# A change to a kernel

A Trainium2 kernel in Tile for eight cores. Each change is traced through the code before it is run; then its result is given, and at the end why.

## The inputs

From the reference program:

~~~python
kernel_name = 'mk_hybrid_d1_jaxref_r4_1b2991'
~~~

The reference program's inputs, by name, type and shape, before any split over the cores:

~~~text
L0_attn_a_x: bfloat16 [2, 1024, 1024]
L0_attn_a_w_attn: bfloat16 [3072, 1024]
L0_attn_a_w_proj: bfloat16 [1024, 1024]
L0_attn_a_adapter_wte: bfloat16 [10, 1024]
L0_attn_a_gating: bfloat16 [1]
L0_attn_b_Wqk_w: bfloat16 [256, 1024]
L0_attn_b_Wqk_b: bfloat16 [256]
L0_attn_b_Wv_w: bfloat16 [128, 1024]
L0_attn_b_Wv_b: bfloat16 [128]
L0_attn_b_Wo_w: bfloat16 [1024, 128]
L0_attn_b_Wo_b: bfloat16 [1024]
L0_ffn_W_base: bfloat16 [1024, 1024]
L0_ffn_b_base: bfloat16 [1024]
L0_ffn_W_router: bfloat16 [8, 1024]
L0_ffn_b_router: bfloat16 [8]
L0_ffn_lora_A: bfloat16 [8, 1024, 16]
L0_ffn_lora_B: bfloat16 [8, 16, 1024]
~~~

## The kernel

This version passes the check below.

~~~python
import numpy as np
from concourse import bass, mybir
from concourse.kernels.custom_comms.operand import DstId, remote_transfer
from concourse.libnrt import (
    PhysicalAddress,
    get_dma_mask_from_physical,
    logical_to_physical_core_id,
)
F32, BF, F16 = mybir.dt.float32, mybir.dt.bfloat16, mybir.dt.float16
AF = mybir.ActivationFunctionType
ALU = mybir.AluOpType
AX = mybir.AxisListType.X
POOL = mybir.EngineType.Pool
ARMS = 256
THRESH = 115200.0
ALL = [list(range(8))]
def input_shard_spec():
    return {"L0_attn_a_x": ("core_a", None, None)}
def _phys(arm, rank):
    lg = arm.logical % 128
    return logical_to_physical_core_id(
        lg - lg % 8 + rank, arm.node_id_4 & 1, trn_type="TRN2"
    )
def _mask(src, dst, taken, want):
    free = get_dma_mask_from_physical(src, dst) & ~taken
    mine = [e for e in range(16) if free >> e & 1][:want]
    assert len(mine) == want, (src, dst, hex(free))
    return sum(1 << e for e in mine)
def _send(dst_phys, engines, sem, src, dst):
    pa = PhysicalAddress.from_phys(dst_phys)
    return remote_transfer(
        dst_ids=[DstId(rid=pa.rid, pnc=pa.pnc)],
        dma_engine_mask=engines,
        remote_sem=sem,
        src=src,
        dst=dst,
    )
def _consts():
    ident = np.eye(128, dtype=np.float32)
    rot = np.zeros((128, 128), np.float32)
    for m in range(128):
        if m % 32 < 16:
            rot[m + 16, m] = -1.0
        else:
            rot[m - 16, m] = 1.0
    theta = 1.0 / 10000.0 ** (np.arange(0, 32, 2, dtype=np.float32) / 32)
    ang = np.arange(1024, dtype=np.float32)[None, :] * theta[np.arange(128) % 16][:, None]
    blk = (np.arange(128)[:, None] // 32 == np.arange(128)[None, :] // 32)
    onesrow = np.zeros((128, 128), np.float32)
    onesrow[::32] = 1.0
    c16 = np.concatenate([ident, rot, blk.astype(np.float32), onesrow, np.cos(ang), np.sin(ang)], 1)
    inv = np.tile(1.0 / np.arange(1, 9, dtype=np.float32), (128, 1))
    c32 = np.concatenate([ident, np.ones((128, 128), np.float32), inv], 1)
    return c16.astype(np.float16), c32.astype(np.float32)
def kernel(tc, ins, outs):
    nc = tc.nc
    I = {k.replace("L0_", ""): v for k, v in ins.items()}
    out = outs[0]
    c16n, c32n = _consts()
    c16d = nc.inline_tensor(c16n, name="c16")
    c32d = nc.inline_tensor(c32n, name="c32")
    mm = nc.tensor.matmul
    V, S, G, P = nc.vector, nc.scalar, nc.gpsimd, nc.tensor
    pid = nc.partition_id()
    grp = pid % 4
    x = I["attn_a_x"]
    from contextlib import ExitStack
    with ExitStack() as es:
        sb = es.enter_context(tc.sbuf_pool(name="sb", bufs=1))
        psum = {}
        def open_psum(name, nx=8):
            psum["nx"] = nx
            if "es" in psum:
                psum["es"].close()
            psum["es"] = ExitStack()
            psum["pool"] = psum["es"].enter_context(tc.psum_pool(name=name, bufs=1, reuse_waits="tile"))
        open_psum("psa")
        es.callback(lambda: psum["es"].close())
        es1 = ExitStack()
        s1 = es1.enter_context(tc.sbuf_pool(name="s1", bufs=1))
        wk = es1.enter_context(tc.sbuf_pool(name="wk1", bufs=2))
        def T(shape, dt, name):
            return sb.tile(shape, dt, name=name)
        def T1(shape, dt, name):
            return s1.tile(shape, dt, name=name)
        def W(shape, dt, tag, bufs=2):
            return wk.tile(shape, dt, name=tag, tag=tag, bufs=bufs)
        def PA(shape=(128, 512), dt=F32):
            return psum["pool"].tile(list(shape), dt, name="A", tag="A", bufs=2)
        def PB(shape=(128, 512), dt=F32):
            return psum["pool"].tile(list(shape), dt, name="B", tag="B", bufs=2)
        def PX(shape=(128, 512), dt=F32):
            return psum["pool"].tile(list(shape), dt, name="X", tag="X", bufs=psum["nx"])
        def PS():
            return psum["pool"].tile([128, 1024], F32, name="S", tag="S", bufs=2)
        c16 = T([128, 512], F16, "c16s")
        cs16 = T1([128, 2048], F16, "cs16")
        c32 = T([128, c32n.shape[1]], F32, "c32s")
        ident, rot = c16[:, 0:128], c16[:, 128:256]
        blk, onesr16 = c16[:, 256:384], c16[:, 384:512]
        cos, sin = cs16[:, 0:1024], cs16[:, 1024:2048]
        ident32, ones32, invk = c32[:, 0:128], c32[:, 128:256], c32[:, 256:264]
        hTa = T1([128, 8, 1024], F16, "hTa")
        waT = T1([128, 8, 768], BF, "waT")
        wan = s1.tile([128, 3, 2, 1024], BF, name="wan", tag="wan")
        xnn = [sb.tile([128, 4, 1024], BF, name=f"xn{h}", tag=f"xn{h}") for h in range(2)]
        xn = [xnn[t // 4][:, t % 4, :] for t in range(8)]
        wa = I["attn_a_w_attn"].rearrange("(s r) c -> s r c", s=3)
        xt_src = x[0]
        SY = nc.sync
        def load_x(t):
            SY.dma_start(out=xn[t], in_=xt_src[t * 128:(t + 1) * 128, :])
        def load_w(s):
            SY.dma_start(out=wan[:, s], in_=wa[s, bass.ds(grp * 256, 256), :].rearrange("(t p) c -> p t c", p=128))
        SY.dma_start(out=c16[:], in_=c16d[:, 0:512])
        load_x(0)
        load_x(1)
        load_x(2)
        load_w(1)
        load_x(3)
        load_w(0)
        SY.dma_start(out=cs16[:], in_=c16d[:, 512:2560])
        load_w(2)
        for t in range(4, 8):
            load_x(t)
        S.preload_act_table_set("natural_log_exp_and_others")
        wte = T1([10, 1024], BF, "wte")
        wr = T([8, 1024], BF, "wr")
        nc.sync.dma_start(out=wte[:], in_=I["attn_a_adapter_wte"][:, :])
        nc.sync.dma_start(out=wr[:], in_=I["ffn_W_router"][:, :])
        gat = T([128, 1], BF, "gat")
        nc.sync.dma_start(out=c32[:], in_=c32d[:, :])
        nc.sync.dma_start(out=gat[:], in_=I["attn_a_gating"][:].rearrange("(o n) -> o n", o=1).to_broadcast([128, 1]))
        wpT = sb.tile([128, 8, 1024], BF, name="wpT", tag="wpf")
        sb0 = sb
        wbT = T([128, 8, 1024], BF, "wbT")
        wqkr = T([128, 8, 256], BF, "wqkr")
        wvr = T([128, 8, 128], BF, "wvr")
        nc.sync.dma_start_transpose(out=wqkr[:], in_=I["attn_b_Wqk_w"][:, :])
        nc.sync.dma_start_transpose(out=wvr[:], in_=I["attn_b_Wv_w"][:, :])
        woN = T([128, 8, 128], BF, "woN")
        nc.sync.dma_start(out=woN[:], in_=I["attn_b_Wo_w"].rearrange("(t p) c -> p t c", p=128))
        bqk = T([1, 256], BF, "bqk")
        nc.sync.dma_start(out=bqk[:], in_=I["attn_b_Wqk_b"].rearrange("(o n) -> o n", o=1))
        bv = T([1, 128], BF, "bv")
        nc.sync.dma_start(out=bv[:], in_=I["attn_b_Wv_b"].rearrange("(o n) -> o n", o=1))
        nc.sync.dma_start_transpose(out=wpT[:], in_=I["attn_a_w_proj"][:, :])
        nc.sync.dma_start_transpose(out=wbT[:], in_=I["ffn_W_base"][:, :])
        xo = T([128, 2, 1024], BF, "xo")
        nc.sync.dma_start(
            out=xo[:], in_=x[0, bass.ds(grp * 256, 256), :].rearrange("(t p) c -> p t c", p=128)
        )
        lA = T([128, 8, 8, 16], BF, "lA")
        for c in range(8):
            nc.sync.dma_start(
                out=lA[:, c], in_=I["ffn_lora_A"][:, c * 128:(c + 1) * 128, :].rearrange("e p r -> p e r")
            )
        lB = T([128, 1024], BF, "lB")
        nc.sync.dma_start(out=lB[:], in_=I["ffn_lora_B"].rearrange("e r o -> (e r) o"))
        bb = T([128, 1024], BF, "bb")
        nc.sync.dma_start(out=bb[:], in_=I["ffn_b_base"].rearrange("(o n) -> o n", o=1).to_broadcast([128, 1024]))
        wob = T([128, 1024], BF, "wob")
        nc.sync.dma_start(out=wob[:], in_=I["attn_b_Wo_b"].rearrange("(o n) -> o n", o=1).to_broadcast([128, 1024]))
        brt = T([128, 8], BF, "brt")
        nc.sync.dma_start(out=brt[:], in_=I["ffn_b_router"].rearrange("(o n) -> o n", o=1).to_broadcast([128, 8]))
        identb = T([128, 128], BF, "identb")
        V.tensor_copy(identb[:], ident)
        blkf = T([128, 128], F32, "blkf")
        V.tensor_copy(blkf[:], blk)
        den_m = T([128, 1], F32, "den_m")
        V.tensor_reduce(den_m[:], ident.rearrange("p (j n) -> p j n", n=32)[:, :, 16], AX, ALU.add)
        id256 = T([128, 128], BF, "id256")
        V.tensor_scalar(id256[:], ident, 1.0 / 256.0, None, ALU.mult)
        onesrow = T([128, 128], BF, "onesrow")
        V.tensor_copy(onesrow[:], onesr16)
        oneb = T([128, 128], BF, "oneb")
        V.memset(oneb[:], 1.0)
        blk4 = T1([128, 32], BF, "blk4")
        V.tensor_copy(blk4[:], blk[:, 0:128:4])
        one1 = T([1, 256], BF, "one1")
        V.memset(one1[:], 1.0)
        eps = T([128, 1], F32, "eps")
        V.memset(eps[:], 1e-5)
        def rsqrt_eps(dst, var):
            S.activation(dst, var, AF.Ln, bias=eps[:])
            S.activation(dst, dst, AF.Exp, scale=-0.5)
        def bn(src, dst):
            st = W([128, 2, 6], F32, "bnst", 4)
            V.bn_stats(st[:, 0, :], src[:, 0:512])
            V.bn_stats(st[:, 1, :], src[:, 512:1024])
            V.bn_aggr(dst, st[:].rearrange("p a b -> p (a b)"))
        hhs, rss, mvs = {}, {}, {}
        def xstat(*ts):
            sts = []
            for n, t in enumerate(ts):
                st = W([128, 2, 6], F32, "bnst", 4)
                sts.append(st)
                mvs[t] = W([128, 2], F32, "mv1", 4)
                V.bn_stats(st[:, 0, :], xn[t][:, 0:512])
                if n:
                    xrstd(ts[n - 1], sts[n - 1])
                V.bn_stats(st[:, 1, :], xn[t][:, 512:1024])
            return lambda: xrstd(ts[-1], sts[-1])
        def xrstd(t, st):
            V.bn_aggr(mvs[t][:], st[:].rearrange("p a b -> p (a b)"))
            rss[t] = W([128, 1], F32, "rs1", 4)
            rsqrt_eps(rss[t][:], mvs[t][:, 1:2])
        def xnorm(t):
            hhs[t] = W([128, 1024], F16, "hh", 2)
            V.tensor_scalar(hhs[t][:], xn[t], mvs[t][:, 0:1], rss[t][:], ALU.subtract, ALU.mult)
        def xtr(t, evac, alloc):
            p = alloc((128, 1024), F16)
            for c in range(8):
                P.transpose(p[:, c * 128:(c + 1) * 128], hhs[t][:, c * 128:(c + 1) * 128], ident)
            evac(hTa[:, :, t * 128:(t + 1) * 128], p[:].rearrange("p (c n) -> p c n", c=8))
        def wtile(s, t, evac):
            p = (PA if s == 2 else PB)((128, 1024), BF)
            for c in range(8):
                P.transpose(p[:, c * 128:(c + 1) * 128], wan[:, s, t, c * 128:(c + 1) * 128], identb[:])
            col = s * 256 + t * 128
            evac(waT[:, :, col:col + 128], p[:].rearrange("p (c n) -> p c n", c=8))
        qT = T1([128, 2, 1024], F16, "qT")
        kT = T1([128, 2, 1024], F16, "kT")
        vv = T1([128, 8, 256], F16, "vv")
        qkp, qkb = {}, {}
        def qk_mm(h, which, i, half):
            col = which * 256 + i * 128
            cs = slice(512 * h, 512 * h + 512)
            key = (h, which, i)
            if half == 0:
                qkp[key] = PB()
            p = qkp[key]
            for c in range(4 * half, 4 * half + 4):
                mm(p[:], waT[:, c, col:col + 128], hTa[:, c, cs], start=(c == 0), stop=(c == 7))
            if half == 1:
                qkb[key] = W([128, 512], F16, "qb")
                (S.copy, V.tensor_copy)[h](qkb[key][:], p[:])
        def qk_rot(h, which, i):
            cs = slice(512 * h, 512 * h + 512)
            p, qb = qkp[h, which, i], qkb[h, which, i]
            mm(p[:], rot, qb[:], start=True, stop=True)
            t1 = W([128, 512], F16, "t1")
            V.tensor_tensor(t1[:], qb[:], cos[:, cs], ALU.mult)
            t2 = W([128, 512], F16, "t2")
            V.tensor_tensor(t2[:], p[:], sin[:, cs], ALU.mult)
            dst = (qT, kT)[which]
            V.tensor_tensor(dst[:, i, cs], t1[:], t2[:], ALU.add)
        def vproj(t):
            p = PB()
            ts = slice(t * 128, t * 128 + 128)
            for c in range(8):
                mm(p[:, 0:256], hTa[:, c, ts], waT[:, c, 512:768], start=(c == 0), stop=(c == 7))
            V.tensor_copy(vv[:, t, :], p[:, 0:256])
        wteT = T1([128, 8, 128], BF, "wteT")
        pas2 = [T1([128, 32, 32], F16, f"pa{h}") for h in range(2)]
        for z in (wteT, *pas2):
            G.memset(z[:], 0.0)
        EN = mybir.EngineType
        es.enter_context(tc.manual_schedule(engines={EN.PE, EN.Activation, EN.DVE, EN.Pool}))
        e1 = xstat(0, 1)
        xnorm(0)
        e1()
        e2 = xstat(2)
        xnorm(1)
        e2()
        xtr(0, S.copy, PA)
        xtr(1, S.copy, PA)
        wtile(1, 0, S.copy)
        e3 = xstat(3)
        xnorm(2)
        e3()
        wtile(1, 1, V.tensor_copy)
        xtr(2, S.copy, PA)
        xnorm(3)
        wtile(0, 0, V.tensor_copy)
        xtr(3, S.copy, PA)
        wtile(0, 1, V.tensor_copy)
        for half in range(2):
            qk_mm(0, 1, 0, half)
        for half in range(2):
            qk_mm(0, 0, 0, half)
        wtile(2, 0, V.tensor_copy)
        qk_rot(0, 1, 0)
        wtile(2, 1, S.copy)
        qk_rot(0, 0, 0)
        vproj(0)
        vproj(1)
        wrT = T([128, 8, 8], BF, "wrT")
        akb = T([128, 2, 128], F16, "akb")
        avb = T([128, 2, 128], F16, "avb")
        def adapter_kv():
            p = PB((128, 1024), BF)
            for c in range(8):
                P.transpose(p[:, c * 16:c * 16 + 10], wte[:, c * 128:(c + 1) * 128], identb[0:10, 0:10])
                P.transpose(p[:, 256 + c * 8:256 + c * 8 + 8], wr[:, c * 128:(c + 1) * 128], identb[0:8, 0:8])
            pv = p[:, 0:128].rearrange("p (c n) -> p c n", c=8)
            for j in range(4):
                V.tensor_copy(wteT[:, :, 32 * j:32 * j + 10], pv[:, :, 0:10])
            V.tensor_copy(wrT[:], p[:, 256:320].rearrange("p (c n) -> p c n", c=8))
        def adapter_k():
            for i in range(2):
                p = PB()
                for c in range(8):
                    mm(p[:, 0:128], waT[:, c, 256 + i * 128:384 + i * 128], wteT[:, c, :], start=(c == 0), stop=(c == 7))
                V.tensor_tensor(akb[:, i, :], p[:, 0:128], blk, ALU.mult)
        def adapter_v():
            p = PB()
            for c in range(8):
                mm(p[:, 0:256], wteT[:, c, :], waT[:, c, 512:768], start=(c == 0), stop=(c == 7))
            for i in range(2):
                V.tensor_tensor(avb[:, i, :], p[:, i * 128:(i + 1) * 128], blk, ALU.mult)
        ya = T1([128, 2, 1024], F16, "ya")
        ad = {}
        def adapter1(h):
            pa = pas2[h]
            sa = PB()
            for u in range(4):
                q0 = (4 * h + u) * 128
                for i in range(2):
                    mm(sa[:, (u * 2 + i) * 40:(u * 2 + i + 1) * 40], qT[:, i, q0:q0 + 128],
                       akb[:, i, :].rearrange("p (j n) -> p j n", n=32)[:, :, 0:10], start=True, stop=True)
            sv = sa[:, 0:320].rearrange("p (g n) -> p g n", n=10)
            mx = W([128, 32], F32, "amx", 1)
            V.tensor_reduce(mx[:], sv, AX, ALU.max)
            sx = W([128, 32, 10], F32, "asx", 1)
            V.tensor_tensor(sx[:], sv, mx[:].rearrange("p (g o) -> p g o", o=1).to_broadcast([128, 32, 10]), ALU.subtract)
            ex = W([128, 32, 10], F32, "aex", 2)
            S.activation(ex[:], sx[:], AF.Exp, scale=1.0 / 32.0)
            ad[h] = pa, ex
        def adapter2(h):
            pa, ex = ad[h]
            sm = W([128, 32], F32, "asm", 1)
            V.tensor_reduce(sm[:], ex[:], AX, ALU.add)
            rc = W([128, 32], F32, "arc", 1)
            V.reciprocal(rc[:], sm[:])
            rg = W([128, 32], F32, "arg", 1)
            V.tensor_scalar(rg[:], rc[:], gat[:, 0:1], None, ALU.mult)
            V.tensor_tensor(pa[:, :, 0:10], ex[:], rg[:].rearrange("p (g o) -> p g o", o=1).to_broadcast([128, 32, 10]), ALU.mult)
        def adapter3(h):
            pa, ex = ad[h]
            pat = PB((128, 1024), F16)
            for u in range(4):
                for i in range(2):
                    g0 = (u * 2 + i) * 4
                    P.transpose(pat[:, i * 512 + u * 128:i * 512 + (u + 1) * 128],
                                pa[:, g0:g0 + 4, :].rearrange("p g n -> p (g n)"), ident)
            pas = W([128, 1024], F16, "pas", 1)
            V.tensor_copy(pas[:], pat[:])
            ad[h] = pas
        def adapter4(h):
            pas = ad[h]
            for i in range(2):
                p = PB()
                mm(p[:], avb[:, i, :], pas[:, i * 512:(i + 1) * 512], start=True, stop=True)
                V.tensor_copy(ya[:, i, h * 512:(h + 1) * 512], p[:])
        yT = T([128, 4, 2, 256], F16, "yT")
        yA = T([128, 8, 256], F16, "yA")
        kvA = T([128, 4, 1024], F16, "kvA")
        def slow_tiles():
            slow = s1.tile([128, 6144], BF, name="slow", tag="wan")
            mwide, mrow = slow[:, 0:1920], slow[:, 3072:5120].rearrange("p (i q) -> p i q", i=2)
            mt = slow[:, 2048:3072].rearrange("p (t n) -> p t n", t=8)
            G.memset(mwide, 0.0)
            G.affine_select(
                mwide, mwide, pattern=[[-1, 1920]], compare_op=ALU.is_ge, fill=-1e30,
                base=896, channel_multiplier=1,
            )
            G.memset(mt, 0.0)
            return mwide, mt, T1([128, 16, 4], F32, "mxa"), mrow
        def max_pass(i, mwide, mt, mxa, mrow):
            for qt in range(8):
                L = (qt + 1) * 128
                for j in range(4):
                    r = slice(32 * j, 32 * j + 32)
                    s = PS()
                    for k0 in range(0, L, 512):
                        n = min(512, L - k0)
                        mm(s[:, k0:k0 + n], qT[r, i, qt * 128:qt * 128 + 128], kT[r, i, k0:k0 + n],
                           start=True, stop=True)
                    dm = W([128, 1024], BF, "dm", 2)
                    V.tensor_tensor_reduce(
                        dm[:, 0:L], s[:, 0:L], mwide[:, 896 - 128 * qt:896 - 128 * qt + L], 1.0, -1e30,
                        ALU.add, ALU.max, mxa[:, i * 8 + qt, j:j + 1],
                    )
            V.tensor_scalar(mt.rearrange("p t (j n) -> p t j n", n=32)[:, :, :, 0], mxa[:, i * 8:i * 8 + 8, :],
                            -1.0, None, ALU.mult)
            pt = PA((128, 1024), BF)
            for qt in range(8):
                P.transpose(pt[:, qt * 128:qt * 128 + 128], mt[:, qt, :], identb[:])
            V.tensor_copy(mrow[:, i, :], pt[:])
        def attn(i, Q, mrow):
            yp, dp = PA(), PA()
            nkb = 4 * Q + 4
            for kb in range(nkb):
                q0 = max(512 * Q, 128 * kb)
                w = 512 * (Q + 1) - q0
                o = q0 - 512 * Q
                ks = slice(kb * 128, kb * 128 + 128)
                pts = []
                for jj in range(2):
                    s = PS()
                    for j2 in range(2):
                        j = 2 * jj + j2
                        r = slice(32 * j, 32 * j + 32)
                        mm(s[:, j2 * 512:j2 * 512 + w], kT[r, i, ks], qT[r, i, q0:q0 + w], start=True, stop=False)
                        mm(s[:, j2 * 512:j2 * 512 + w], onesrow[r, :], mrow[r, i, q0:q0 + w], start=False, stop=True)
                    pt = W([128, 2, 512], BF, "pt", 7)
                    S.activation(pt[:, :, 0:w], s[:].rearrange("p (j q) -> p j q", j=2)[:, :, 0:w], AF.Exp,
                                 scale=float(32 ** -0.5))
                    if q0 == 128 * kb:
                        G.affine_select(pt[:, :, 0:128], pt[:, :, 0:128], pattern=[[0, 2], [1, 128]],
                                        compare_op=ALU.is_ge, fill=0.0, base=0, channel_multiplier=-1)
                    pts.append(pt)
                for lhs_ones, acc in ((False, yp), (True, dp)):
                    for j in range(4):
                        r = slice(32 * j, 32 * j + 32)
                        l = oneb[:, 0:32] if lhs_ones else vv[:, kb, i * 128 + 32 * j:i * 128 + 32 * j + 32]
                        mm(acc[r, o:512], l, pts[j // 2][:, j % 2, 0:w], start=(kb == 0), stop=(kb == nkb - 1))
            rc = W([128, 512], F32, "rc", 1)
            V.reciprocal(rc[:], dp[:])
            yn = W([128, 512], F32, "ys", 1)
            V.tensor_tensor(yn[:], yp[:], rc[:], ALU.mult)
            cs = slice(512 * Q, 512 * Q + 512)
            G.tensor_tensor(yT[:, 2 * Q:2 * Q + 2, i, :], yn[:].rearrange("p (d q) -> p d q", d=2),
                            ya[:, i, cs].rearrange("p (d q) -> p d q", d=2), ALU.add)
        def attn_fast(i, Q, fill, prev=None):
            nkb = 4 * Q + 4
            acc = []
            todo = []
            def av(kb, pts, o, w):
                for n in range(2):
                    for j in range(4):
                        vc = i * 128 + 32 * j
                        l = oneb[:, 0:32] if n else vv[:, kb, vc:vc + 32]
                        mm(acc[n][32 * j:32 * j + 32, o:512], l, pts[j // 2][:, j % 2, 0:w],
                           start=(kb == 0), stop=(kb == nkb - 1))
            for kb in range(nkb):
                q0 = max(512 * Q, 128 * kb)
                w = 512 * (Q + 1) - q0
                pts = []
                for jj in range(2):
                    s = PS()
                    for j2 in range(2):
                        r = slice(64 * jj + 32 * j2, 64 * jj + 32 * j2 + 32)
                        mm(s[:, j2 * 512:j2 * 512 + w], kT[r, i, kb * 128:kb * 128 + 128], qT[r, i, q0:q0 + w],
                           start=True, stop=True)
                    pt = W([128, 2, 512], BF, "pt", 7)
                    S.activation(pt[:, :, 0:w], s[:].rearrange("p (j q) -> p j q", j=2)[:, :, 0:w], AF.Exp,
                                 scale=float(32 ** -0.5))
                    if q0 == 128 * kb:
                        G.affine_select(pt[:, :, 0:128], pt[:, :, 0:128], pattern=[[0, 2], [1, 128]],
                                        compare_op=ALU.is_ge, fill=0.0, base=0, channel_multiplier=-1)
                    pts.append(pt)
                fill()
                fill()
                if kb == 0:
                    if prev:
                        prev()
                    acc += [PA(), PA()]
                    yp, dp = acc
                todo.append((kb, pts, q0 - 512 * Q, w))
                if len(todo) > 2:
                    av(*todo.pop(0))
            while todo:
                av(*todo.pop(0))
            yv = yT[:, 2 * Q:2 * Q + 2, i, :]
            def add_adapter(d=None):
                if d is None:
                    V.tensor_tensor(yv, yv, ya[:, i, 512 * Q:512 * Q + 512].rearrange("p (d q) -> p d q", d=2), ALU.add)
                else:
                    q0 = 512 * Q + 256 * d
                    V.tensor_tensor(yv[:, d], yv[:, d], ya[:, i, q0:q0 + 256], ALU.add)
            def unit_end(final=False):
                rc = W([128, 512], F32, "rc", 1)
                for d in range(2) if final else (None,):
                    qs = slice(0, 512) if d is None else slice(256 * d, 256 * d + 256)
                    S.activation(rc[:, qs], dp[:, qs], AF.Ln)
                    S.activation(rc[:, qs], rc[:, qs], AF.Exp, scale=-1.0)
                    if final:
                        V.tensor_tensor(yv[:, d], yp[:, qs], rc[:, qs], ALU.mult)
                        add_adapter(d)
                    else:
                        V.tensor_tensor(yv, yp[:].rearrange("p (d q) -> p d q", d=2), rc[:].rearrange("p (d q) -> p d q", d=2), ALU.mult)
            return unit_end, add_adapter
        woP = s1.tile([128, 8, 256], BF, name="woP", tag="wan")
        wqk2 = sb.tile([128, 2, 8, 8, 32], BF, name="wqk2", tag="xn0")
        wvo = sb.tile([128, 4096], BF, name="wvo", tag="xn1")
        wq2, wk2 = wqk2[:, 0], wqk2[:, 1]
        wv2 = wvo[:, 0:2048].rearrange("p (c h e) -> p c h e", c=8, h=8)
        woT = wvo[:, 2048:4096].rearrange("p (i o) -> p i o", i=2)
        bias2 = T([1, 3, 8, 32], BF, "bias2")
        def prep_wo():
            G.memset(woP[:], 0.0)
            G.tensor_copy(woP[:].rearrange("p t (h e) -> p t h e", e=32)[:, :, :, 0:16],
                          woN[:].rearrange("p t (h e) -> p t h e", e=16))
        def prep_woT(i):
            p = PB((128, 1024), BF)
            for t in range(8):
                P.transpose(p[:, t * 128:(t + 1) * 128], woP[:, t, i * 128:(i + 1) * 128], identb[:])
            V.tensor_copy(woT[:, i, :], p[:])
        def prep_qk(n):
            raw = wqkr[:].rearrange("p c (h e two) -> p (c h) e two", e=16, two=2)
            w2 = (wq2, wk2)[n]
            G.memset(w2, 0.0)
            G.tensor_copy(w2.rearrange("p c h e -> p (c h) e")[:, :, 0:16], raw[:, :, :, n])
        def prep_v():
            G.memset(wvo[:, 0:2048], 0.0)
            G.tensor_copy(wv2.rearrange("p c h e -> p (c h) e")[:, :, 0:16],
                          wvr[:].rearrange("p c (h e) -> p (c h) e", e=16))
        def prep_b():
            G.memset(bias2[:], 0.0)
            for n in range(2):
                G.tensor_copy(bias2[0:1, n, :, 0:16], bqk[0:1, :].rearrange("p (h e two) -> p h e two", e=16, two=2)[:, :, :, n])
            G.memset(bias2[0:1, 1:3, :, 16:17], -256.0)
            G.memset(bias2[0:1, 2, :, 16:17], 1.0)
            G.tensor_copy(bias2[0:1, 2, :, 0:16], bv[0:1, :].rearrange("p (h e) -> p h e", e=16))
        nmx = W([128, 2], F32, "nmx", 1)
        okf = T1([1, 1], mybir.dt.int32, "okf")
        sqs = {}
        def norm_sq(h):
            cs = slice(512 * h, 512 * h + 512)
            for n, m in enumerate((qT, kT)):
                sqs[h, n] = W([128, 2, 512], BF, "sq", 2)
                V.tensor_tensor(sqs[h, n][:], m[:, :, cs], m[:, :, cs], ALU.mult)
        def norm_max(h):
            p = PB()
            for n in range(4):
                mm(p[32 * n:32 * n + 32, :], blk4[:], sqs[h, n // 2][:, n % 2, :], start=True, stop=True)
            V.tensor_reduce(nmx[:, h:h + 1], p[:], AX, ALU.max)
        nm1 = W([128, 1], F32, "nm1", 1)
        def bound1():
            V.tensor_tensor(nm1[:], nmx[:, 0:1], nmx[:, 1:2], ALU.max)
        def bound2():
            p = PB()
            mm(p[0:1, 0:128], nm1[:], ident32, start=True, stop=True)
            nr = W([1, 128], F32, "nr", 1)
            V.tensor_copy(nr[:], p[0:1, 0:128])
            npr = W([1, 64], F32, "npr", 1)
            V.tensor_tensor(npr[:], nr[:, 0:64], nr[:, 64:128], ALU.mult)
            nx = W([1, 1], F32, "nx", 1)
            V.tensor_reduce(nx[:], npr[:], AX, ALU.max)
            V.tensor_scalar(okf[:], nx[:], THRESH, None, ALU.is_le)
        L = lambda f, *a: (lambda: f(*a))
        work = []
        def fill():
            if work:
                work.pop(0)()
        def drain():
            while work:
                work.pop(0)()
        evac4 = (V.tensor_copy, PB)
        def seq(*fs):
            return lambda: [f() for f in fs]
        def qkm(*a):
            return seq(L(qk_mm, *a, 0), L(qk_mm, *a, 1))
        def xst(t):
            xstat(t)()
        adds = []
        def unit(i, Q, prev):
            end, add = attn_fast(i, Q, fill, prev)
            adds.append(add)
            drain()
            return end
        work += [seq(L(vproj, 2), L(xst, 4)), seq(L(vproj, 3), L(xnorm, 4)), seq(qkm(0, 1, 1), L(xst, 5)),
                 seq(L(xtr, 4, *evac4), L(xnorm, 5)), seq(qkm(0, 0, 1), L(xst, 6)),
                 seq(L(qk_rot, 0, 1, 1), L(xtr, 5, *evac4)), L(xnorm, 6), seq(L(qk_rot, 0, 0, 1), L(xst, 7))]
        end = unit(0, 0, None)
        work += [seq(L(xtr, 6, *evac4), L(xnorm, 7)), L(vproj, 4), seq(L(vproj, 5), L(xtr, 7, *evac4)), L(vproj, 6), qkm(1, 0, 0),
                 qkm(1, 1, 0), seq(L(qk_rot, 1, 0, 0), L(vproj, 7)), L(qk_rot, 1, 1, 0)]
        end = unit(1, 0, end)
        nop = lambda: None
        work += [L(prep_wo), qkm(1, 0, 1), L(prep_qk, 1), qkm(1, 1, 1), seq(L(qk_rot, 1, 0, 1), L(prep_qk, 0)), L(qk_rot, 1, 1, 1),
                 L(adapter_kv), L(norm_sq, 0), L(adapter_k), L(adapter_v), L(norm_max, 0), L(adapter1, 0), nop, L(adapter2, 0), nop, L(adapter3, 0)]
        end = unit(0, 1, end)
        ec = ExitStack()
        cc = ec.enter_context(tc.collective(replica_groups=ALL, shared_outs=[yA[:], kvA[:]], sems=2, alternate_barrier_sems=True))
        work += [L(prep_b), seq(L(adapter4, 0), L(norm_sq, 1)), L(prep_v), L(adapter1, 1), seq(L(norm_max, 1), L(bound1)), adds[0],
                 L(adapter2, 1), L(bound2), adds[1], L(adapter3, 1), L(prep_woT, 0), L(adapter4, 1), L(prep_woT, 1), adds[2]]
        end = unit(1, 1, end)
        end(True)
        ok = nc.values_load(okf[:], min_val=0, max_val=1)
        with tc.If(ok == 0):
            st = slow_tiles()
            for i in range(2):
                max_pass(i, *st)
                for Q in range(2):
                    attn(i, Q, st[3])
        for arm in tc.SwitchCoreId([POOL], n=ARMS):
            me = arm.logical % 8
            g, ch = me % 4, me - me % 4
            src = _phys(arm, me)
            taken, tr = 0, []
            for d in range(4):
                dst = _phys(arm, ch + d)
                m = _mask(src, dst, taken, 4)
                taken |= m
                tr.append(_send(dst, m, cc.sems[0].sem, yT[:, d], yA[:, 2 * g:2 * g + 2, :]))
            cc.remote_dma_fused(tr)
        cc.wait_inc(cc.sems[0], 16, acquire=[yA[:]])
        es1.close()
        sb = es.enter_context(tc.sbuf_pool(name="s2", bufs=1, reuse_waits="tile"))
        wk = es.enter_context(tc.sbuf_pool(name="wk2", bufs=2, reuse_waits="tile"))
        def half(o):
            return slice(512 * o, 512 * o + 512)
        class Ln:
            def __init__(self, x, t):
                self.x, self.t = x[:, t, :], t
                self.st = W([128, 2, 6], F32, "bnst", 4)
            def stat(self, o):
                V.bn_stats(self.st[:, o, :], self.x[:, half(o)])
            def rstd(self):
                self.rstd1()
                self.rstd2()
            def rstd1(self):
                self.m2 = W([128, 2], F32, "m2", 2)
                self.rs = W([128, 1], F32, "rs", 2)
                self.nmr = W([128, 1], F32, "nmr", 2)
                V.bn_aggr(self.m2[:], self.st[:].rearrange("p a b -> p (a b)"))
                rsqrt_eps(self.rs[:], self.m2[:, 1:2])
            def rstd2(self):
                V.scalar_tensor_tensor(self.nmr[:], self.m2[:, 0:1], -1.0, self.rs[:], ALU.mult, ALU.mult)
            def norm(self, nv=640):
                self.h = W([128, 1024], F16, "h", 2)
                V.tensor_scalar(self.h[:, 0:nv], self.x[:, 0:nv], self.m2[:, 0:1], self.rs[:], ALU.subtract, ALU.mult)
                if nv < 1024:
                    S.activation(self.h[:, 640:1024], self.x[:, 640:1024], AF.Identity, bias=self.nmr[:], scale=self.rs[:])
            def tr(self, hT, second=S.copy):
                ts = slice(self.t * 128, self.t * 128 + 128)
                for o, cp in ((0, V.tensor_copy), (1, second)):
                    p = PX((128, 512), F16)
                    for c in range(4):
                        cc_ = slice((4 * o + c) * 128, (4 * o + c + 1) * 128)
                        P.transpose(p[:, c * 128:(c + 1) * 128], self.h[:, cc_], ident)
                    cp(hT[:, 4 * o:4 * o + 4, ts], p[:].rearrange("p (c n) -> p c n", c=4))
        class Ffn:
            def __init__(self, mmx, resid, xmid, xout):
                self.mmx, self.resid, self.xmid, self.xout = mmx, resid, xmid, xout
                self.hT = W([128, 8, 256], F16, "hT", 2)
                self.ln = [Ln(xmid, t) for t in range(2)]
                self.px, self.m, self.wx, self.hw, self.pb, self.xb = {}, {}, {}, {}, {}, {}
            def x(self, t, o):
                self.px[t, o] = PX()
                self.mmx(t, o, self.px[t, o][:])
            def xev(self, t, o, bias=True):
                V.tensor_tensor(self.xmid[:, t, half(o)], self.px[t, o][:], self.resid(t, o), ALU.add)
                if o == 1 and bias:
                    self.addb(t)
            def addb(self, t):
                if True:
                    self.xb[t] = W([128, 1024], F32, "xb", 2)
                    G.tensor_tensor(self.xb[t][:], self.xmid[:, t, :], bb[:], ALU.add)
            def proj(self, t):
                ts = slice(t * 128, t * 128 + 128)
                self.m[t] = m = PX()
                for c in range(8):
                    mm(m[:, 0:8], self.hT[:, c, ts], wrT[:, c, :], start=(c == 0), stop=(c == 7))
                for c in range(8):
                    mm(m[:, 128:256], lA[:, c].rearrange("p e r -> p (e r)"), self.hT[:, c, ts], start=(c == 0), stop=(c == 7))
            def router_steps(self, t):
                z = W([128, 8], F32, "z", 2)
                V.tensor_tensor(z[:], self.m[t][:, 0:8], brt[:], ALU.add)
                yield
                zs = W([128, 8], F32, "zs", 2)
                V.max(zs[:], z[:])
                yield
                cu = W([128, 8], F32, "cu", 2)
                V.tensor_tensor_scan(cu[:], ones32[:, 0:8], zs[:], 0.0, ALU.mult, ALU.add)
                yield
                tk = W([128, 8], F32, "tk", 2)
                V.scalar_tensor_tensor(tk[:], cu[:], -1.0, invk, ALU.add, ALU.mult)
                yield
                nt = W([128, 1], F32, "nt", 2)
                V.tensor_reduce(nt[:], tk[:], AX, ALU.max, negate=True)
                yield
                self.wx[t] = wx = W([128, 8, 16], F16, "wx", 2)
                V.tensor_scalar(wx[:], z[:].rearrange("p (e o) -> p e o", o=1).to_broadcast([128, 8, 16]), nt[:], 0.0,
                                ALU.add, ALU.max)
                yield
            def router(self, t):
                list(self.router_steps(t))
            def lora(self, t):
                m = self.m[t]
                mm(m[:, 256:384], self.wx[t][:].rearrange("p e r -> p (e r)"), ident, start=True, stop=True)
                wxT = W([128, 128], F32, "wxT", 2)
                S.copy(wxT[:], m[:, 256:384])
                self.hw[t] = W([128, 128], F16, "hw", 2)
                V.tensor_tensor(self.hw[t][:], m[:, 128:256], wxT[:], ALU.mult)
            def base(self, t, o, alloc=PX, cr=(0, 8)):
                if cr[0] == 0:
                    self.pb[t, o] = alloc()[:, 0:512]
                ts = slice(t * 128, t * 128 + 128)
                for c in range(*cr):
                    mm(self.pb[t, o], self.hT[:, c, ts], wbT[:, c, half(o)], start=(c == 0), stop=False)
            def out(self, t, o):
                mm(self.pb[t, o], self.hw[t][:], lB[:, half(o)], start=False, stop=True)
                V.tensor_tensor(self.xout(t, o), self.pb[t, o], self.xb[t][:, half(o)], ALU.add)
            def front_x(self):
                f, l0 = self, self.ln[0]
                f.x(0, 0)
                f.xev(0, 0)
                f.x(0, 1)
                l0.stat(0)
                f.xev(0, 1)
                l0.stat(1)
            def front_y(self, early=False):
                f, (l0, l1) = self, self.ln
                f.x(1, 0)
                f.xev(1, 0)
                if not early:
                    l0.rstd()
                f.x(1, 1)
                if not early:
                    l0.norm()
                l1.stat(0)
                if not early:
                    l0.tr(f.hT)
                f.xev(1, 1)
                l1.stat(1)
                f.proj(0)
                l1.rstd()
                f.base(0, 0)
                l1.norm()
                f.router(0)
                l1.tr(f.hT)
                f.lora(0)
                f.base(0, 1)
                f.out(0, 0)
        x1 = sb.tile([128, 2, 1024], F32, name="x1", tag="x13")
        x2 = T([128, 2, 1024], F32, "x2")
        def proj_a(t, o, p):
            for c in range(8):
                mm(p, yA[:, c, t * 128:(t + 1) * 128], wpT[:, c, half(o)], start=(c == 0), stop=(c == 7))
        open_psum("psd")
        f = Ffn(proj_a, lambda t, o: xo[:, t, half(o)], x1, lambda t, o: x2[:, t, half(o)])
        f.front_x()
        f.front_y()
        n2 = [Ln(x2, t) for t in range(2)]
        x2b = [W([128, 1024], F32, "xb", 2) for _ in range(2)]
        hT = W([128, 8, 256], F16, "hT", 2)
        q2 = T([128, 2, 256], F16, "q2")
        q2m = T([128, 2, 256], F16, "q2m")
        kv = T([128, 1024], F16, "kv")
        pkv = {}
        def qk2(n, w2, t0, nt, dst):
            if n not in pkv:
                pkv[n] = PX()
            p = pkv[n][:].rearrange("p (i q) -> p i q", i=2)
            ts = slice(t0 * 128, (t0 + nt) * 128)
            for i in range(2):
                for c in range(8):
                    mm(p[:, i, ts], w2[:, c, 4 * i:4 * i + 4, :].rearrange("p h e -> p (h e)"), hT[:, c, ts], start=(c == 0), stop=False)
                mm(p[:, i, ts], bias2[0:1, n, 4 * i:4 * i + 4, :].rearrange("p h e -> p (h e)"), one1[0:1, 0:128 * nt],
                   start=False, stop=True)
            S.copy(dst.rearrange("p (i q) -> p i q", i=2)[:, :, ts], p[:, :, ts])
        def v2(t):
            if 2 not in pkv:
                pkv[2] = PX()
            p = pkv[2][:, t * 256:(t + 1) * 256]
            for c in range(8):
                mm(p, hT[:, c, t * 128:(t + 1) * 128], wv2[:, c].rearrange("p h e -> p (h e)"), start=(c == 0), stop=False)
            mm(p, one1[0:1, 0:128], bias2[0:1, 2].rearrange("p h e -> p (h e)"), start=False, stop=True)
            V.tensor_copy(kv[:, 512 + t * 256:512 + (t + 1) * 256], p)
        def add_wob(t):
            G.tensor_tensor(x2b[t][:], x2[:, t, :], wob[:], ALU.add)
        n2[0].stat(0)
        f.proj(1)
        f.out(0, 1)
        f.router(1)
        n2[0].stat(1)
        f.base(1, 0)
        n2[0].rstd()
        n2[0].norm()
        f.lora(1)
        n2[0].tr(hT)
        f.out(1, 0)
        n2[1].stat(0)
        f.base(1, 1)
        f.out(1, 1)
        n2[1].stat(1)
        n2[1].rstd()
        qk2(1, wk2, 0, 1, kv[:, 0:512])
        v2(0)
        n2[1].norm()
        n2[1].tr(hT)
        qk2(1, wk2, 1, 1, kv[:, 0:512])
        v2(1)
        for arm in tc.SwitchCoreId([POOL], n=ARMS):
            me = arm.logical % 8
            g, ch = me % 4, me - me % 4
            src = _phys(arm, me)
            taken, tr = 0, []
            for d in range(4):
                dst = _phys(arm, ch + d)
                m = _mask(src, dst, taken, 4)
                taken |= m
                tr.append(_send(dst, m, cc.sems[1].sem, kv[:, :], kvA[:, (g - d) % 4, :]))
            cc.remote_dma_fused(tr)
        for t in range(2):
            add_wob(t)
        for i in range(2):
            p = PX()
            for c in range(8):
                mm(p[:, 0:256], wq2[:, c, 4 * i:4 * i + 4, :].rearrange("p h e -> p (h e)"), hT[:, c, :], start=(c == 0), stop=False)
            mm(p[:, 0:256], bias2[0:1, 0, 4 * i:4 * i + 4, :].rearrange("p h e -> p (h e)"), one1[:], start=False, stop=True)
            S.copy(q2[:, i, :], p[:, 0:256])
        open_psum("psb", 3)
        mxb = T([128, 4, 4, 3], F32, "mxb")
        mtb = T([128, 4, 128], BF, "mtb")
        V.memset(mtb[:], 0.0)
        y2 = T([128, 2, 256], F16, "y2")
        kk4 = kvA[:].rearrange("p k (i n) -> p k i n", n=256)
        order = [(0, 0), (1, 0), (0, 1), (1, 1)]
        mps = {}
        def mpm(g, n):
            i, t = order[g]
            mps[g, n] = ps2 = [PX(), PX()]
            w = 512 if n < 2 else 256
            for u in range(2):
                j = 2 * (n % 2) + u
                r = slice(32 * j, 32 * j + 32)
                mm(ps2[u][:, 0:w], q2[r, i, t * 128:t * 128 + 128], kk4[r, 1:3, i, :] if n < 2 else kk4[r, 3, i, :],
                   start=True, stop=True)
        def mpr(g, n, *us):
            w = 512 if n < 2 else 256
            for u in us or (0, 1):
                V.tensor_reduce(mxb[:, g, 2 * (n % 2) + u, n // 2:n // 2 + 1], mps[g, n][u][:, 0:w], AX, ALU.max)
        def mpair(g, n):
            mpm(g, n)
            mpr(g, n)
        ows = {}
        def own(i, jj, red=True):
            ows[i, jj] = ps2 = [PX(), PX()]
            for t in range(2):
                for u in range(2):
                    r = slice(64 * jj + 32 * u, 64 * jj + 32 * u + 32)
                    mm(ps2[u][:, t * 256:t * 256 + 256], q2[r, i, t * 128:t * 128 + 128], kv[r, i * 256:i * 256 + 256],
                       start=True, stop=True)
            if red:
                ownr(i, jj, 0, 1)
        def ownr(i, jj, *us):
            for u in us:
                V.tensor_reduce(mxb[:, i:4:2, 2 * jj + u, 2], ows[i, jj][u][:].rearrange("p (t n) -> p t n", t=2), AX, ALU.max)
        own(0, 0)
        own(0, 1)
        own(1, 0)
        cc.wait_inc(cc.sems[1], 16, acquire=[kvA[:]])
        ec.close()
        fin = [sb0.tile([128, 8, 512], BF, name="fin0", tag="wpf"), T([128, 8, 512], BF, "fin1"),
               T([128, 8, 512], BF, "fin2"), sb0.tile([128, 8, 512], BF, name="fin3", tag="xn0")]
        ov = out.rearrange("b (g t p) c -> t p (b g) c", g=4, p=128)
        cc = es.enter_context(tc.collective(replica_groups=ALL, shared_outs=[q[:] for q in fin], sems=4, alternate_barrier_sems=True))
        x3 = sb.tile([128, 2, 1024], F32, name="x3", tag="x13")
        x4 = [T([128, 512], BF, f"x4{n}") for n in range(4)]
        def mfin1(g):
            V.tensor_reduce(mtb[:, g, :].rearrange("p (j n) -> p j n", n=32)[:, :, 16], mxb[:, g], AX, ALU.max)
        mf = {}
        def mfm(g):
            mf[g] = PX()
            mm(mf[g][:, 0:128], mtb[:, g, :], id256[:], start=True, stop=True)
        def mfa(g):
            i, t = order[g]
            ts = slice(t * 128, t * 128 + 128)
            V.tensor_tensor(q2m[:, i, ts], mf[g][:, 0:128], q2[:, i, ts], ALU.add)
        accs, epts, rcs = {}, {}, {}
        def es_(g, hf, jj):
            i, t = order[g]
            s = PS()
            for b4 in range(4):
                kk, tt = 2 * hf + b4 // 2, b4 % 2
                for j2 in range(2):
                    r = slice(64 * jj + 32 * j2, 64 * jj + 32 * j2 + 32)
                    c0 = j2 * 512 + b4 * 128
                    mm(s[:, c0:c0 + 128], kvA[r, kk, i * 256 + tt * 128:i * 256 + tt * 128 + 128], q2m[r, i, t * 128:t * 128 + 128],
                       start=True, stop=True)
            pt = W([128, 2, 512], BF, "pt", 6)
            S.activation(pt[:].rearrange("p a b -> p (a b)"), s[:], AF.Exp)
            epts[g, hf, jj] = pt
        def eav(g, hf):
            i, t = order[g]
            if hf == 0:
                accs[g] = psum["pool"].tile([128, 256], F32, name="acc", tag="acc", bufs=1)
            a = accs[g]
            for n in range(2 if g == 3 else 1):
                for b4 in range(4):
                    kk, tt = 2 * hf + b4 // 2, b4 % 2
                    for j in range(4):
                        vo = 512 + tt * 256 + i * 128 + 32 * j
                        l = oneb[:, 0:32] if n else kvA[:, kk, vo:vo + 32]
                        mm(a[32 * j:32 * j + 32, 128 * n:128 * n + 128], l, epts[g, hf, j // 2][:, j % 2, b4 * 128:b4 * 128 + 128],
                           start=(hf == 0 and b4 == 0 and n == 0), stop=(hf == 1 and b4 == 3 and (n == 1 or g < 3)))
        dns = {}
        def edn(g):
            dns[g] = W([128, 128], F32, "dn", 2)
            S.activation(dns[g][:], accs[g][:, 0:128], AF.Copy, scale=den_m[:, 0:1])
        def efin1(g):
            p = PX()
            mm(p[:, 0:128], blkf[:], dns[g][:], start=True, stop=True)
            rc = W([128, 128], F32, "rc", 2)
            S.activation(rc[:], p[:, 0:128], AF.Ln)
            S.activation(rc[:], rc[:], AF.Exp, scale=-1.0)
            rcs[g] = rc
        def efin2(g):
            i, t = order[g]
            V.scalar_tensor_tensor(y2[:, i, t * 128:t * 128 + 128], accs[g][:, 0:128], float(128 ** -0.5), rcs[g][:], ALU.mult, ALU.mult)
        def proj_b(t, o, p):
            for i in range(2):
                mm(p, y2[:, i, t * 128:(t + 1) * 128], woT[:, i, half(o)], start=(i == 0), stop=(i == 1))
        def ship(n, t, cs):
            for arm in tc.SwitchCoreId([POOL], n=ARMS):
                me = arm.logical % 8
                src, dst = _phys(arm, me), _phys(arm, 0)
                if me:
                    cc.remote_dma_fused([_send(dst, get_dma_mask_from_physical(src, dst), cc.sems[n].sem, x4[n][:], fin[n][:, me, :])])
                else:
                    if n == 0:
                        cc.wait_entry_barrier(synchronizes=[fin[0][:]])
                    cnt = sum(bin(get_dma_mask_from_physical(_phys(arm, r), dst)).count("1") for r in range(1, 8))
                    cc.wait_inc(cc.sems[n], cnt, acquire=[fin[n][:]])
            with tc.If(pid == 0):
                nc.sync.dma_start(out=ov[t][:, 0, cs], in_=x4[n][:])
                for a, b in ((1, 4), (4, 8)):
                    nc.sync.dma_start(out=ov[t][:, a:b, cs], in_=fin[n][:, a:b, :])
        f = Ffn(proj_b, lambda t, o: x2b[t][:, half(o)], x3, lambda t, o: x4[2 * t + o][:])
        l0, l1 = f.ln
        for n in range(4):
            mpair(0, n)
        own(1, 1, False)
        mfin1(0)
        ownr(1, 1, 0)
        mfm(0)
        mfa(0)
        ownr(1, 1, 1)
        es_(0, 0, 0)
        mpair(1, 0)
        es_(0, 0, 1)
        mpair(1, 1)
        mpm(1, 2)
        es_(0, 1, 0)
        mpr(1, 2)
        mpair(1, 3)
        mfin1(1)
        es_(0, 1, 1)
        mpm(2, 0)
        mpr(2, 0, 0)
        eav(0, 0)
        mfm(1)
        mfa(1)
        mpr(2, 0, 1)
        es_(1, 0, 0)
        for g in (1, 2):
            mpair(g + 1, 1)
            eav(g - 1, 1)
            edn(g - 1)
            es_(g, 0, 1)
            mpair(g + 1, 2)
            mpair(g + 1, 3)
            mfin1(g + 1)
            efin1(g - 1)
            es_(g, 1, 0)
            if g == 1:
                mpm(3, 0)
                mpr(3, 0, 0)
            es_(g, 1, 1)
            mfm(g + 1)
            efin2(g - 1)
            mfa(g + 1)
            if g == 1:
                mpr(3, 0, 1)
            eav(g, 0)
            es_(g + 1, 0, 0)
        eav(2, 1)
        edn(2)
        es_(3, 0, 1)
        f.x(0, 0)
        f.xev(0, 0)
        efin1(2)
        efin2(2)
        es_(3, 1, 0)
        f.x(0, 1)
        l0.stat(0)
        es_(3, 1, 1)
        f.xev(0, 1)
        l0.stat(1)
        eav(3, 0)
        l0.rstd1()
        l0.norm(1024)
        eav(3, 1)
        rc = W([128, 128], F32, "rc", 2)
        S.activation(rc[:], accs[3][:, 128:256], AF.Ln)
        S.activation(rc[:], rc[:], AF.Exp, scale=-1.0)
        rcs[3] = rc
        l0.tr(f.hT)
        efin2(3)
        f.x(1, 0)
        f.x(1, 1)
        f.proj(0)
        r = f.router_steps(0)
        f.xev(1, 0)
        l1.stat(0)
        f.xev(1, 1, False)
        next(r)
        l1.stat(1)
        next(r)
        l1.rstd1()
        next(r)
        next(r)
        next(r)
        next(r)
        f.base(0, 0, PS)
        f.lora(0)
        l1.rstd2()
        l1.norm()
        f.out(0, 0)
        ship(0, 0, half(0))
        f.addb(1)
        l1.tr(f.hT)
        f.proj(1)
        f.base(0, 1, PS)
        f.router(1)
        f.out(0, 1)
        ship(1, 0, half(1))
        f.lora(1)
        open_psum("psg")
        f.base(1, 0)
        f.out(1, 0)
        ship(2, 1, half(0))
        f.base(1, 1)
        f.out(1, 1)
        ship(3, 1, half(1))
~~~

## The check

Each version is built for the chip and then run in the instruction-level simulator with its race detector on. The run must end, and the outputs must be finite and agree with the reference within bounds. A version can fail by a data race, a semaphore race, a deadlock, NaN or inf, wrong values, a read of memory that it has not written, or a refusal by the build. The simulator fills memory that was never written with NaN and refuses most reads of bytes that still belong to an earlier tile. Tile gives a tile its slot at its first write; tiles of one tag take their slots in the order in which the code first writes them, while other ready work may be reordered; a deadlock over slots is found when the kernel is built.

## Change 1, to the kernel above

~~~diff
--- before.py
+++ after.py
@@ -427,13 +427,12 @@
             nkb = 4 * Q + 4
             acc = []
             todo = []
-            def av(kb, pts, o, w):
-                for n in range(2):
-                    for j in range(4):
-                        vc = i * 128 + 32 * j
-                        l = oneb[:, 0:32] if n else vv[:, kb, vc:vc + 32]
-                        mm(acc[n][32 * j:32 * j + 32, o:512], l, pts[j // 2][:, j % 2, 0:w],
-                           start=(kb == 0), stop=(kb == nkb - 1))
+            def av(n, kb, pts, o, w):
+                for j in range(4):
+                    vc = i * 128 + 32 * j
+                    l = oneb[:, 0:32] if n else vv[:, kb, vc:vc + 32]
+                    mm(acc[n][32 * j:32 * j + 32, o:512], l, pts[j // 2][:, j % 2, 0:w],
+                       start=(kb == 0), stop=(kb == nkb - 1))
             for kb in range(nkb):
                 q0 = max(512 * Q, 128 * kb)
                 w = 512 * (Q + 1) - q0
@@ -451,18 +450,20 @@
                         G.affine_select(pt[:, :, 0:128], pt[:, :, 0:128], pattern=[[0, 2], [1, 128]],
                                         compare_op=ALU.is_ge, fill=0.0, base=0, channel_multiplier=-1)
                     pts.append(pt)
-                fill()
-                fill()
+                    if len(todo) > 1:
+                        av(jj, *todo[0])
+                    fill()
+                if len(todo) > 1:
+                    todo.pop(0)
                 if kb == 0:
                     if prev:
                         prev()
                     acc += [PA(), PA()]
                     yp, dp = acc
                 todo.append((kb, pts, q0 - 512 * Q, w))
-                if len(todo) > 2:
-                    av(*todo.pop(0))
             while todo:
-                av(*todo.pop(0))
+                av(0, *todo[0])
+                av(1, *todo.pop(0))
             yv = yT[:, 2 * Q:2 * Q + 2, i, :]
             def add_adapter(d=None):
                 if d is None:
@@ -561,21 +562,21 @@
             adds.append(add)
             drain()
             return end
-        work += [seq(L(vproj, 2), L(xst, 4)), seq(L(vproj, 3), L(xnorm, 4)), seq(qkm(0, 1, 1), L(xst, 5)),
-                 seq(L(xtr, 4, *evac4), L(xnorm, 5)), seq(qkm(0, 0, 1), L(xst, 6)),
-                 seq(L(qk_rot, 0, 1, 1), L(xtr, 5, *evac4)), L(xnorm, 6), seq(L(qk_rot, 0, 0, 1), L(xst, 7))]
+        work += [seq(L(vproj, 2), L(xst, 4)), seq(L(vproj, 3), L(xnorm, 4)), seq(L(qk_mm, 0, 1, 1, 0), L(xst, 5)), L(qk_mm, 0, 1, 1, 1),
+                 seq(L(xtr, 4, *evac4), L(xnorm, 5)), seq(L(qk_rot, 0, 1, 1), L(xst, 6)), L(qk_mm, 0, 0, 1, 0), L(qk_mm, 0, 0, 1, 1),
+                 seq(L(xtr, 5, *evac4), L(xnorm, 6)), seq(L(qk_rot, 0, 0, 1), L(xst, 7))]
         end = unit(0, 0, None)
-        work += [seq(L(xtr, 6, *evac4), L(xnorm, 7)), L(vproj, 4), seq(L(vproj, 5), L(xtr, 7, *evac4)), L(vproj, 6), qkm(1, 0, 0),
-                 qkm(1, 1, 0), seq(L(qk_rot, 1, 0, 0), L(vproj, 7)), L(qk_rot, 1, 1, 0)]
+        work += [seq(L(xtr, 6, *evac4), L(xnorm, 7)), L(vproj, 4), L(xtr, 7, *evac4), L(vproj, 5), L(qk_mm, 1, 0, 0, 0),
+                 L(qk_mm, 1, 0, 0, 1), L(vproj, 6), L(qk_rot, 1, 0, 0)]
         end = unit(1, 0, end)
-        nop = lambda: None
-        work += [L(prep_wo), qkm(1, 0, 1), L(prep_qk, 1), qkm(1, 1, 1), seq(L(qk_rot, 1, 0, 1), L(prep_qk, 0)), L(qk_rot, 1, 1, 1),
-                 L(adapter_kv), L(norm_sq, 0), L(adapter_k), L(adapter_v), L(norm_max, 0), L(adapter1, 0), nop, L(adapter2, 0), nop, L(adapter3, 0)]
+        work += [L(prep_wo), L(qk_mm, 1, 1, 0, 0), L(qk_mm, 1, 1, 0, 1), L(vproj, 7), L(qk_rot, 1, 1, 0), seq(L(qk_mm, 1, 0, 1, 0), L(prep_qk, 1)),
+                 L(qk_mm, 1, 0, 1, 1), L(adapter_kv), L(qk_rot, 1, 0, 1), L(norm_sq, 0), L(qk_mm, 1, 1, 1, 0), seq(L(qk_mm, 1, 1, 1, 1), L(prep_qk, 0)),
+                 L(adapter_k), L(qk_rot, 1, 1, 1), L(norm_max, 0), L(adapter_v)]
         end = unit(0, 1, end)
         ec = ExitStack()
         cc = ec.enter_context(tc.collective(replica_groups=ALL, shared_outs=[yA[:], kvA[:]], sems=2, alternate_barrier_sems=True))
-        work += [L(prep_b), seq(L(adapter4, 0), L(norm_sq, 1)), L(prep_v), L(adapter1, 1), seq(L(norm_max, 1), L(bound1)), adds[0],
-                 L(adapter2, 1), L(bound2), adds[1], L(adapter3, 1), L(prep_woT, 0), L(adapter4, 1), L(prep_woT, 1), adds[2]]
+        work += [L(prep_b), L(adapter1, 0), L(norm_sq, 1), L(prep_v), L(adapter2, 0), L(adapter1, 1), L(norm_max, 1), L(adapter2, 1), L(adapter3, 0),
+                 L(bound1), seq(L(adapter4, 0), adds[0]), L(bound2), L(adapter3, 1), L(prep_woT, 0), seq(L(adapter4, 1), adds[1]), seq(L(prep_woT, 1), adds[2])]
         end = unit(1, 1, end)
         end(True)
         ok = nc.values_load(okf[:], min_val=0, max_val=1)
~~~

### Trace

1. The diff in order.
 - `av` takes `n` as an argument and writes only `acc[n]` (tag A, 2 banks).
 - The kb loop puts `av(jj, *todo[0])` and one `fill()` after each jj, pops afterwards, and the tail calls both halves (tags S, A, `pt`).
 - The work lists of units (0,0), (1,0), (0,1) and (1,1) are reordered, with `qk_mm` halves as separate items (tag B, 2 banks; `qb`, `hh`, `sq`, `aex`, `pas`).
 - `nop` goes.

2. Does each block still get exactly one `av` for each n?
 - At kb=0 and kb=1, `len(todo)` is 0 and 1, so nothing runs.
 - At kb=2, todo holds kb0 and kb1. jj=0 runs `av(0, kb0)` and jj=1 runs `av(1, kb0)`. The list does not change between them, and the same test then pops kb0.
 - At kb=3, kb1 goes; at kb=7 in a Q=1 unit, kb5 goes.
 - Two entries remain, and the tail runs n=0 on `todo[0]` and n=1 on the popped entry, which is the same one.
 - `acc` is filled at kb=0, before its first index at kb=2. Closed.

3. Do the accumulation flags survive the split?
 - `acc[0]` and `acc[1]` are separate [128,512] F32 tiles of one bank each. Each j owns one quadrant.
 - `start=(kb == 0)` comes first in each quadrant with o=0, so all 512 columns are covered. In a Q=0 unit, later blocks use o=128 and up on the diagonal.
 - The Trainium skill's PSUM page says `first_mm` clears only its own bank and the quadrants written. The S and B matmuls now interleaved lie in other banks, so they cannot clear these bits.
 - The same holds for a `qk_mm` group left open between its c=0..3 and c=4..7 halves: no other tile occupies its bank.

4. Does `pt` with 7 buffers suffice?
 - At kb=2, jj=0, four tiles of kb0 and kb1 are live plus one new. jj=1 makes six.
 - kb0's two are read for the last time by `av(1, kb0)`. At kb=3 the peak is again six, below 7.
 - S has two slots, each read by its own Exp written right after it; nothing holds one across an item.
 - A: `prev()` reads the old pair at kb=0, and the new pair is first written at kb=2. No item in the work lists uses `PA`.

5. Can tag B deadlock, now that a `qk_mm` tile is held over more items? A cycle over B alone needs a third live tile while PE is in program order.
 - Unit (0,0), ten items. (0,1,1) is opened at item 3 and closed by `qk_rot` at item 6; item 5, `xtr` 4, takes the other slot and releases it through `V.tensor_copy`. (0,0,1) is opened at 7, `xtr` 5 is at 9, and the rotation is at 10. The peak is two.
 - Unit (1,0): (1,0,0) is open over items 5 to 8, with `vproj(6)` between. Two.
 - Unit (0,1): (1,1,0) is open over 2 to 5 with `vproj(7)`; (1,0,1) over 6 to 9 with `adapter_kv`; (1,1,1) over 11 to 14 with `adapter_k`. The last allocates two B tiles, but the first is consumed by `V.tensor_tensor(akb...)` before the second is written. Two at a time.
 - Does this need a slot to be taken out of rotation? The kernel that passes holds (0,1,1), uses one B tile for `xtr` 4, then writes (0,0,1) before the rotation of (0,1,1). Strict rotation would have locked there, so a free slot is taken.

6. Is normalised data ready in unit (0,0)?
 - Stats 4, 5, 6, 7 are at items 1, 3, 6, 10. Norms 4, 5, 6 are at 2, 5, 9, and norm 7 is in the next unit's item 1. Each follows its stat.
 - `hh` (2): norm 5 follows `xtr` 4 and norm 6 follows `xtr` 5, so one is pending at a time. `mv1` and `rs1` have 4 slots.
 - Eight fills run in the loop. Items 9 and 10 run in `drain()`, before unit (1,0) reads `qT[:, 1, 0:512]`.
 - `qb` has two slots and one is live here.

7. Unit (1,0): `vproj` 4 and 5 read hTa tiles 4 and 5, written in unit (0,0). `qk_mm(1,0,0,0)` at item 5 reads hTa columns 512..1023; `xtr` 6 and 7 are items 1 and 3. `vproj(6)` follows. Rotation at item 8 supplies `qT[:, 0, 512:1024]` for unit (0,1) from its kb=0.

8. Unit (0,1): does kb=4 read `kT[:, 0, 512:640]` before it is written?
 - Items 1 and 2 run at kb0, 3 and 4 at kb1, 5 and 6 at kb2. `qk_rot(1,1,0)` is item 5, two blocks before kb=4.
 - `vproj(7)` is item 4; `vv[:, 7]` is read only in the tail.
 - `adapter_kv` (8) writes `wteT` before `adapter_k` (13) and `adapter_v` (16). `norm_sq(0)` (10) precedes `norm_max(0)` (15) and reads columns 0..511 of both i, done earlier.
 - For unit (1,1), qT and kT of i=1 come at items 9 and 14.

9. Unit (1,1), sixteen items for sixteen fills.
 - `adapter1(0)` (2) reads `akb`, then `adapter2(0)` (5), `adapter1(1)` (6) and `adapter2(1)` (8). `aex` has two slots, so ex0 and ex1 fit; `amx` and `asx` are consumed within `adapter1`.
 - `pas` has one slot: `adapter3(0)` (9) writes it, `adapter4(0)` (11) reads it, `adapter3(1)` (13) rewrites it. `ad[1]` is still the pair when `adapter3(1)` unpacks it.
 - `sq`: `norm_sq(1)` (3) follows `norm_max(0)` of the earlier unit, and `norm_max(1)` (7) precedes `bound1` (10) and `bound2` (12). `okf` is written before `values_load`.

10. Do the adds meet written data?
 - `adds[0]` (11) follows `adapter4(0)`, which writes ya columns 0..511 for both i. `adds[1]` (15) uses the same columns for i=1.
 - `adds[2]` (16) needs `ya[:, 0, 512:1024]`, from `adapter4(1)` at 15, and yT of unit (0,1), written by `prev()` at kb=0.
 - The final `add_adapter(d)` comes after the drain. Each add still appears once.

11. Shared tags: `woP` (tag wan) is written after the last `wtile`, and both `prep_woT` still precede the `slow` tile. `wqk2` takes xn0 at item 6 of unit (0,1), after `xnorm(3)`. `wvo` takes xn1 in unit (1,1), after `xnorm(7)`. `nop` has no remaining use. No tile shape or buffer count changes, and no operand is new to an engine.

12. Nothing found leads to a failure. The riskiest new access is `adapter_k` allocating twice from B while (1,1,1) is held; the `V.tensor_tensor(akb[:, i, :], ...)` inside its loop releases the first tile. Next is kT at kb=4, closed by `L(qk_rot, 1, 1, 0)` as item 5. The forecast is a pass.

Verdict before the run: it passes the check (chance of passing: 93 in 100).

### Result

The version passed the check.

## Why change 1 passed

A near version deadlocked:

~~~text
concourse.bass_interp.DeadlockException: Deadlock detected!
Tile pas_1228 (needed by I-1229, InstTensorCopy from kernel.py::348) is waiting for a slot of tag 'pas' (without tag= or offset=, a tile's tag is its name) of pool 'wk1' (bufs=1); all of that tag's slots are held by pas_1196.
Tile B_1259 (needed by I-1260, InstMatmult from kernel.py::354) is waiting for a slot of tag 'B' (without tag= or offset=, a tile's tag is its name) of pool 'psa' (bufs=2); all of that tag's slots are held by B_1219, B_1240.
If the tiles on a line above must be live at the same time, raise bufs= for their tag or give some of them another tag.
[cut]
~~~

From that version to this one:

~~~diff
--- before.py
+++ after.py
@@ -577,5 +577,5 @@
         cc = ec.enter_context(tc.collective(replica_groups=ALL, shared_outs=[yA[:], kvA[:]], sems=2, alternate_barrier_sems=True))
         work += [L(prep_b), L(adapter1, 0), L(norm_sq, 1), L(prep_v), L(adapter2, 0), L(adapter1, 1), L(norm_max, 1), L(adapter2, 1), L(adapter3, 0),
-                 L(bound1), L(adapter3, 1), L(bound2), seq(L(adapter4, 0), adds[0]), L(prep_woT, 0), seq(L(adapter4, 1), adds[1]), seq(L(prep_woT, 1), adds[2])]
+                 L(bound1), seq(L(adapter4, 0), adds[0]), L(bound2), L(adapter3, 1), L(prep_woT, 0), seq(L(adapter4, 1), adds[1]), seq(L(prep_woT, 1), adds[2])]
         end = unit(1, 1, end)
         end(True)
~~~

The place that could most easily have broken is the single slot `pas = W([128, 1024], F16, "pas", 1)`. `adapter3(h)` writes it with `V.tensor_copy(pas[:], pat[:])`, and `adapter4(h)` reads it in its matmuls, so `adapter4(0)` must be written before `adapter3(1)`.

This version lists `seq(L(adapter4, 0), adds[0]), L(bound2), L(adapter3, 1)`. The old tile's last readers therefore precede the next first write.

The near version lists `L(adapter3, 1), L(bound2), seq(L(adapter4, 0), adds[0])`. Its message says `pas_1228` waits while `pas_1196` holds the only slot. The release of `pas_1196` needs the matmuls of `adapter4(0)`, which are written later. The copy that frees `adapter3(1)`'s `pat` is the very `InstTensorCopy` that waits, so one B slot stays taken. `bound2` likely holds the other, because its `V.tensor_copy(nr[:], p[0:1, 0:128])` stands behind the blocked copy on the Vector engine. `B_1259`, likely in `adapter4(0)`, then finds both B slots held.

The rule comes from the message together with the fixed engine order set by `tc.manual_schedule`. The accumulator split holds because both calls use the same `todo[0]` before `todo.pop(0)`.

On a chip. No chip run of this version is shown, and a pass in the simulator leaves that open.

The trace in hindsight. The forecast was right. Step 9 decided it: "`pas` has one slot: `adapter3(0)` (9) writes it, `adapter4(0)` (11) reads it, `adapter3(1)` (13) rewrites it", which is the order the near version breaks.

Step 12 misranks the risk, naming "`adapter_k` allocating twice from B"; the near run shows the one-slot `pas` order as the tight place.

Step 11 is right that "`nop` has no remaining use": the diff removes every use. The work-list lengths 10, 8, 16 and 16 recount correctly, against 8, 8, 16 and 16 fills in the loops, as do the six live `pt` tiles. Step 5 rested on an inference about how a free slot is chosen; the pass settles that B does not deadlock.

To carry over. When work items are reordered under a manual schedule, check for each one-buffer tag that the last reader of the old tile is written before the first write of the next, and which PSUM slots the blocked copy would keep held.
